# A change to a kernel

A Trainium2 kernel in raw Bass. Each change is traced through the code before it is run; then its result is given, and at the end why.

## The inputs

The reference program's inputs, by name, type and shape:

~~~text
x: float32 [2, 2048, 512]
ctx_1024: float32 [2, 77, 512]
mask_SxS_ik1: int32 [2048, 2048]
mask_BxS2_ik0: int32 [2, 77]
L0_xattn_q_w: float32 [512, 512]
L0_xattn_q_b: float32 [512]
L0_xattn_k_w: float32 [512, 512]
L0_xattn_k_b: float32 [512]
L0_xattn_v_w: float32 [512, 512]
L0_xattn_v_b: float32 [512]
L0_xattn_o_w: float32 [512, 512]
L0_xattn_o_b: float32 [512]
L0_xattn_cq_w: float32 [512, 512]
L0_xattn_cq_b: float32 [512]
L0_xattn_ck_w: float32 [512, 512]
L0_xattn_ck_b: float32 [512]
L0_xattn_cv_w: float32 [512, 512]
L0_xattn_cv_b: float32 [512]
L0_xattn_co_w: float32 [512, 512]
L0_xattn_co_b: float32 [512]
L0_xattn_lin1_w: float32 [512, 2048]
L0_xattn_lin1_b: float32 [2048]
L0_xattn_lin2_w: float32 [2048, 512]
L0_xattn_lin2_b: float32 [512]
L0_xattn_ln1_g: float32 [512]
L0_xattn_ln1_b: float32 [512]
L0_xattn_ln2_g: float32 [512]
L0_xattn_ln2_b: float32 [512]
L0_xattn_ln3_g: float32 [512]
L0_xattn_ln3_b: float32 [512]
L1_xattn_Wq: float32 [512, 1024]
L1_xattn_bq: float32 [1024]
L1_xattn_Wk: float32 [512, 1024]
L1_xattn_bk: float32 [1024]
L1_xattn_Wv: float32 [512, 1024]
L1_xattn_bv: float32 [1024]
L1_xattn_Wo: float32 [1024, 512]
L1_xattn_bo: float32 [512]
L1_xattn_gamma: float32 [512]
L1_xattn_beta: float32 [512]
~~~

## The kernel

This version passes the check below. Parts that the changes do not touch are left out, as marked.

~~~python
from contextlib import ExitStack
import concourse.bass as bass
from concourse import mybir
F32 = mybir.dt.float32
F32R = mybir.dt.float32r
BF16 = mybir.dt.bfloat16
I32 = mybir.dt.int32
ALU = mybir.AluOpType
ACT = mybir.ActivationFunctionType
AX = mybir.AxisListType
P = 128
B, S, D = 2, 2048, 512
TOK = B * S
KC = D // P
H0, HD0 = 16, 32
# ... lines 16 to 22 left out
class Count:
    def __init__(self, sem, step=1, ahead=0):
        self.sem, self.step, self.ahead, self.start = sem, step, ahead, step * ahead
    def done(self, n):
        return n * self.step + self.step * (self.ahead + 1)
    def room(self, n, ring):
        assert ring <= self.ahead
        return n * self.step + self.step * (self.ahead + 1 - ring)
class Banks:
    def __init__(self, psum, ready, read, names):
        self.psum, self.ready, self.read, self.names = psum, ready, read, names
        self.at = {name: n for n, name in enumerate(names)}
        self.per_bank = [len(range(b, len(names), 8)) for b in range(8)]
        assert len(self.at) == len(names) >= 8
# ... lines 37 to 43 left out
    def drained(self, rnd, name):
# ... lines 45 to 60 left out
class Stage:
    def __init__(self, nc, ctx, name):
        self.nc, self.ctx, self.name, self.sems = nc, ctx, name, []
        ctx.push(self.clear)
    def clear(self, failed, *_):
        if failed:
            return
        with self.nc.Block() as block:
            @block.gpsimd
            def _(pool):
                self.nc.clear_and_free_semaphores(self.sems)
    def sb(self, name, shape, dt=F32):
        return self.ctx.enter_context(self.nc.sbuf_tensor(f"{self.name}_{name}", shape, dt))
    def halves(self, name, shape):
        return [self.sb(f"{name}_{h}", shape, F32R) for h in ("hi", "lo")]
    def sem(self, name):
        self.sems.append(self.nc.alloc_semaphore(f"{self.name}_{name}"))
        return self.sems[-1]
    def count(self, name, step=1, ahead=0):
        return Count(self.sem(name), step, ahead)
    def banks(self, psum, names):
        return Banks(psum, self.sem("ready"), [self.sem(f"read{b}") for b in range(8)], names)
def rows_of(m):
# ... lines 84 to 117 stand in the diff
    made = st.sem("made")
    with nc.Block() as block:
        @block.gpsimd
        def _(pool):
            pool.memset(ident[:, :], 0.0).then_inc(made, 1)
            pool.memset(half[:, :], -0.5).then_inc(made, 1)
            pool.memset(ones[:, :], 1.0).then_inc(made, 1)
            pool.wait_ge(made, 3)
            pool.affine_select(out=ident[:, :], in_=ident[:, :], compare_op=ALU.not_equal, fill=1.0,
                               base=0, pattern=[[-1, P]], channel_multiplier=1).then_inc(made, 1)
            pool.wait_ge(made, 4)
    return ident, half, ones
class Tail:
    def __init__(self, st, tiles, residual, out, bias, gain, shift, minus_half, depth=2, bias_in_product=False):
# ... lines 132 to 135 left out
        self.rows = [st.sb(f"row_{n}", [P, D]) for n in ("bias", "gain", "shift")]
# ... lines 137 to 159 left out
    def load_rows(self, sp):
        for row, src in zip(self.rows, self.rows_dram):
            sp.dma_start(row[:, :], src.partition_broadcast(P)).then_inc(self.rows_in.sem, 16)
    def load(self, sp, rnd, t):
        n, k, s = self.tile(rnd, t)
        f, _ = self.residual_place(rnd, t)
        sp.wait_ge(self.var_done.sem, self.var_done.room(n, self.depth))
        sp.dma_start(self.res[f][:, :], self.residual[bass.ds(n * P, P), :]).then_inc(self.res_in[f].sem, 16)
    def start_dve(self, dve):
        dve.sem_inc(self.var_done.sem, self.var_done.start)
    def store(self, sp, rnd, t):
        n, k, s = self.tile(rnd, t)
        sp.wait_ge(self.finished.sem, self.finished.done(n))
        sp.dma_start(self.out[bass.ds(n * P, P), :], self.y[s][:, :]).then_inc(self.stored[s].sem, 16)
    def run_sync(self, sp, rounds, load_x, parts=1, lead=0):
        def round_of(rnd, left):
            for t in range(self.tiles):
# ... lines 177 to 195 stand in the diff
            round_of(rounds - left, left)
        for c in self.stored:
            sp.wait_ge(c.sem, c.done(rounds * (self.tiles // 2) - 1))
    def start_pool(self, pool):
        pool.sem_inc(self.gained.sem, self.gained.start)
        pool.wait_ge(self.rows_in.sem, self.rows_in.done(2))
    def pool_bias(self, pool, rnd, t):
        n, k, s = self.tile(rnd, t)
        f, m = self.residual_place(rnd, t)
        pool.wait_ge(self.res_in[f].sem, self.res_in[f].done(m))
        pool.tensor_tensor(self.res[f][:, :], self.res[f][:, :], self.rows[0][:, :], ALU.add).then_inc(self.biased.sem, 1)
    def dve_sum(self, dve, rnd, t, banks, name, step=None):
# ... lines 208 to 214 left out
        dve.wait_ge(self.gained.sem, self.gained.room(n, 2))
# ... lines 216 to 229 left out
    def dve_norm(self, dve, rnd, t):
        n, k, s = self.tile(rnd, t)
        dve.wait_ge(self.rstd_done.sem, self.rstd_done.done(n))
        dve.tensor_scalar(self.sum[s][:, :], self.sum[s][:, :], self.mean_var[s][:, 0:1], self.rstd[s][:, :],
                          ALU.subtract, ALU.mult).then_inc(self.normed.sem, 1)
    def pool_finish(self, pool, rnd, t):
        n, k, s = self.tile(rnd, t)
        pool.wait_ge(self.normed.sem, self.normed.done(n))
        pool.wait_ge(self.stored[s].sem, self.stored[s].room(k, 1))
        pool.tensor_tensor(self.y[s][:, :], self.sum[s][:, :], self.rows[1][:, :], ALU.mult).then_inc(self.gained.sem, 1)
        pool.wait_ge(self.gained.sem, self.gained.done(n))
        pool.tensor_tensor(self.y[s][:, :], self.y[s][:, :], self.rows[2][:, :], ALU.add).then_inc(self.finished.sem, 1)
def project(nc, psum, ident, x, mask, weights, biases, halves, v_dram, bias_dram, open_max):
    T = 4
    CH = T * P
    BR = S // CH
    ROUNDS = B * BR
    MT = S // P // ROUNDS
    with ExitStack() as ctx:
        st = Stage(nc, ctx, "project")
# ... lines 250 to 254 left out
        brow = st.sb("bv", [P, D])
# ... lines 256 to 277 left out
        with nc.Block() as block:
            @block.sync
            def _(sp):
                for t, src in zip(bcol, biases[:2]):
                    sp.dma_start(t[:, :], src.rearrange("(c p) -> p c", p=P), allow_slow_non_contiguous=True).then_inc(biases_in.sem, 16)
                sp.dma_start(brow[:, :], biases[2].partition_broadcast(P)).then_inc(biases_in.sem, 16)
                def load(r):
                    sp.wait_ge(banks.ready, banks.made_before(r, f"xt{KC - 1}"))
                    sp.dma_start(xn[:, :, :], tokens_of(x, r * CH, T)).then_inc(x_in.sem, 16)
                    for m in range(MT):
                        sp.wait_ge(bias_made.sem, bias_made.room(r * MT + m, MT))
                        sp.dma_start(mi[m][:, :], mask[bass.ds((r * MT + m) * P, P), :]).then_inc(mask_in[m].sem, 16)
                def store(r):
                    for m in range(MT):
                        sp.wait_ge(bias_made.sem, bias_made.done(r * MT + m))
                        sp.dma_start(bias_dram[bass.ds((r * MT + m) * P, P), :], mb[m][:, :]).then_inc(bias_out[m].sem, 16)
# ... lines 294 to 312 left out
                for c in stores:
                    sp.wait_ge(c.sem, c.done(ROUNDS - 1))
# ... lines 315 to 345 left out
            def _(act):
                act.wait_ge(biases_in.sem, biases_in.done(2))
                def one(r):
                    for c in range(KC):
                        act.wait_ge(banks.ready, banks.made(r, f"xt{c}"))
                        act.wait_ge(banks.ready, banks.made_before(r, f"v{T - 1}"))
                        act.activation(xt[0][:, c, :], banks.bank(f"xt{c}"), ACT.Copy).then_inc(xt_hi.sem, 1)
                    for m, n in enumerate("qk"):
                        act.wait_ge(halves_out[m].sem, halves_out[m].room(r, 1))
                        for o in range(KC):
                            act.wait_ge(banks.ready, banks.made(r, f"{n}{o}"))
                            act.activation(out[m][0][:, o, :], banks.bank(f"{n}{o}"), ACT.Identity,
                                                     bias=bcol[m][:, o:o + 1]).then_inc(out_hi.sem, 1)
                rounds(act, one)
# ... lines 360 to 396 left out
def choose_window(nc, psum, ones, open_max, choice):
    NB, NT = S // KEYS, S // P
    with ExitStack() as ctx:
        st = Stage(nc, ctx, "choose")
        is_open = st.sb("is_open", [P, NT * NB])
        rows = st.sb("rows", [P, NB])
        full, empty, which = st.sb("full", [P, NB]), st.sb("empty", [P, NB]), st.sb("which", [P, NB])
# ... lines 404 to 433 left out
            def _(pe):
                pe.wait_ge(step, 1)
                pe.matmul(psum[:, 0, 0:NT * NB], ones[:, :], is_open[:, :], start=True, stop=True).then_inc(counted, 1)
def attend(nc, psum, ident, halves, v_dram, bias_dram, att_dram, sums_dram, blocks, first):
    NK = blocks * KEYS
    G = 4
    NT = S // P
# ... lines 441 to 447 left out
    WS, HEADS = NS // U, SETS * HU
    ROUNDS = B * H0 // HEADS
# ... lines 450 to 457 left out
    with ExitStack() as ctx:
        st = Stage(nc, ctx, f"attend{blocks}")
        bias = st.sb("bias", [P, NT, NK], BF16)
# ... lines 461 to 488 left out
        with nc.Block() as block:
            @block.sync
            def _(sp):
                def load(i, m):
                    sp.wait_ge(scored.sem, scored.room(i * N + ((m + 1) * NS - 1), N))
                    for u in range(HU):
                        row = i * (HEADS * HD0) + (m * HU + u) * HD0
                        for part in range(4):
                            rows = slice(part * HD0, (part + 1) * HD0)
                            sp.dma_start(kst[m][u][rows, :].bitcast(F32), halves[1][part % 2][
                                bass.ds(row, HD0), bass.ds(first * KEYS, NK)]).then_inc(kq_in[m].sem, 16)
                            sp.dma_start(qst[m][u][rows, :].bitcast(F32), halves[0][part // 2][
                                bass.ds(row, HD0), :]).then_inc(kq_in[m].sem, 16)
                def store(i, m):
                    sp.wait_ge(taken.sem, taken.done(i * (N // U) + ((m + 1) * WS - 1)))
                    for u in range(HU):
# ... lines 505 to 507 left out
                        sp.dma_start(sums_dram[bass.ds(head, 1), :],
                                     ao[m][u * MV + HD0:u * MV + HD0 + 1, :]).then_inc(stored[m].sem, 16)
# ... lines 510 to 523 left out
                for m in range(SETS):
                    sp.wait_ge(stored[m].sem, stored[m].done(ROUNDS - 1))
            @block.tensor
            def _(pe):
# ... lines 528 to 531 left out
                def score(i, n):
# ... lines 533 to 535 left out
                    pe.wait_ge(masked.sem, masked.room(i * N + n, 4))
                    pe.matmul(psum[:, n % 4, :], qst[m][u][:, qt * P:(qt + 1) * P],
                                        kst[m][u][:, kb * KEYS:(kb + 1) * KEYS], start=True, stop=True).then_inc(scored.sem, 1)
                def turn(i, n):
                    pe.wait_ge(exped.sem, exped.done(i * N + n))
                    pe.wait_ge(moved.sem, moved.room(i * N + n, 2))
# ... lines 542 to 545 left out
                def weigh(i, n):
# ... lines 547 to 549 left out
                    if k == 0:
                        pe.wait_ge(moved.sem, moved.done(i * N + n + (U - 1)))
                        pe.wait_ge(taken.sem, taken.room(i * (N // U) + w, 2))
# ... lines 553 to 577 left out
            def _(act):
# ... lines 579 to 585 left out
                def move(i, n):
                    j, w, u = n % G, n // U, n % U // G
                    act.wait_ge(turned.sem, turned.done(i * N + n))
                    act.wait_ge(summed.sem, summed.room(i * (N // U * G) + (w * G + (G - 1)), 2 * G))
                    res = psum[:, TOFS + n % 2, :]
                    if blocks == 1:
                        act.activation(pt[w % 2][u][:, :, j * P:(j + 1) * P], res.rearrange("p (c q) -> p c q", q=P),
                                       ACT.Copy).then_inc(moved.sem, 1)
                    else:
                        act.activation(pt[w % 2][u][:, j, :], res, ACT.Copy).then_inc(moved.sem, 1)
# ... lines 596 to 609 left out
            def _(pool):
                for m in range(SETS):
                    pool.sem_inc(stored[m].sem, stored[m].start)
                    for u in range(HU):
                        pool.memset(vh[m][u][:, :, HD0:], 1.0).then_inc(ones_set.sem, 1)
                pool.wait_ge(ones_set.sem, ones_set.done(HEADS - 1))
                pool.wait_ge(fixed_in.sem, fixed_in.done(B))
                with pool.Fori(0, ROUNDS) as i:
                    for m in range(SETS):
                        pool.wait_ge(summed.sem, summed.room(i * (N // U * G) + ((m + 1) * WS * G - 1), N // U * G))
                        pool.sem_inc(passed, 1)
                        for u in range(HU):
                            pool.tensor_copy(vh[m][u][:, :, 0:HD0], v[:, :, :, :].rearrange("p t b n -> p t (b n)")[
                                :, :, bass.ds(i * (HEADS * HV) + (m * HU + u) * HV, HD0)]).then_inc(v_here[m].sem, 1)
            @block.vector
            def _(dve):
# ... lines 626 to 628 left out
                def mask(i, n):
                    _, _, qt, kb = place(n)
                    dve.wait_ge(scored.sem, scored.done(i * N + n))
                    dve.wait_ge(turned.sem, turned.room(i * N + n, PLACES))
# ... lines 633 to 636 left out
                    if n % G == G - 1:
                        g, p = i * (N // G) + n // G, n // G % 4
                        dve.wait_ge(masked.sem, masked.done(i * N + n))
                        if blocks == 1:
                            dve.tensor_scalar(neg[:, p, :], mx[:, p, :], -SCALE, None, ALU.mult).then_inc(shifted.sem, 1)
                        else:
                            dve.tensor_reduce(gmx[:, p:p + 1], mx[:, p, :], AX.X, ALU.max).then_inc(group_max.sem, 1)
                            dve.wait_ge(group_max.sem, group_max.done(g))
                            dve.tensor_scalar(neg[:, p, 0:1], gmx[:, p:p + 1], -SCALE, None, ALU.mult).then_inc(shifted.sem, 1)
                def take(i, n):
                    w, m = n // U, n // NS
                    if w % WS == 0:
                        dve.wait_ge(stored[m].sem, stored[m].room(i, 1))
# ... lines 650 to 655 left out
                            mask(i + (n + SCORE) // N, (n + SCORE) % N)
                        if n % U == U - 1:
                            take(i, n)
                for n in range(SCORE):
                    mask(0, n)
# ... lines 661 to 685 stand in the diff
    ROUNDS = TOK // CH
    HT = P // HD0
# ... lines 688 to 720 stand in the diff
                for sem in banks.read:
                    pe.sem_inc(sem, 1)
                pe.wait_ge(bias_split, 2)
                pe.wait_ge(one_set, 1)
                with pe.Fori(0, ROUNDS // 2) as k:
                    for u in range(2):
                        for t in range(T):
                            pe.wait_ge(banks.read_of(f"y{u}{t}"), banks.free(k, f"y{u}{t}"))
                            for n, h in enumerate(bias_row):
                                pe.matmul(banks.bank(f"y{u}{t}"), one_row[:, :], h[:, :], start=n == 0, stop=False)
                            for c in range(KC):
                                if t == 0:
                                    pe.wait_ge(split.sem, split.done(k * 2 * KC + (u * KC + c)))
                                last = product(pe, banks.bank(f"y{u}{t}"),
                                               [h[:, c, t * P:(t + 1) * P] for h in at[u]],
                                               [h[:, c, :] for h in w], False, c == KC - 1)
                            last.then_inc(banks.ready, 1)
            @block.scalar
            def _(act):
                act.sem_inc(at_hi.sem, at_hi.start)
                act.wait_ge(tail.rows_in.sem, tail.rows_in.done(2))
                act.activation(bias_row[0][:, :], tail.rows[0][0:1, :], ACT.Copy).then_inc(bias_split, 1)
                with act.Fori(0, ROUNDS // 2) as k:
                    for u in range(2):
                        act.wait_ge(banks.ready, banks.made_before(k, f"y{u}{T - 1}"))
                        for c in range(KC):
                            act.wait_ge(divided.sem, divided.done(k * 2 * KC + (u * KC + c)))
                            act.activation(at[u][0][:, c, :], quo[:, c, :], ACT.Copy).then_inc(at_hi.sem, 1)
            @block.vector
            def _(dve):
                tail.start_dve(dve)
# ... lines 752 to 764 stand in the diff
                        dve.tensor_tensor(at[u][1][:, c, :], quo[:, c, :], at[u][0][:, c, :].bitcast(F32),
                                          ALU.subtract).then_inc(split.sem, 1)
                def tails(k, u):
                    for t in range(T):
                        tail.dve_sum(dve, k, u * T + t, banks, f"y{u}{t}")
                        if t > 0:
                            tail.dve_norm(dve, k, u * T + t - 1)
                    tail.dve_norm(dve, k, u * T + T - 1)
                dve.wait_ge(bias_split, 1)
                dve.tensor_tensor(bias_row[1][:, :], tail.rows[0][0:1, :], bias_row[0][:, :].bitcast(F32),
                                  ALU.subtract).then_inc(bias_split, 1)
# ... lines 776 to 785 left out
            def _(pool):
                tail.start_pool(pool)
                pool.memset(one_row[:, :].bitcast(F32), 1.0).then_inc(one_set, 1)
                with pool.Fori(0, ROUNDS // 2) as k:
                    for t in range(2 * T):
                        tail.pool_rstd(pool, k, t)
                        if t > 0:
                            tail.pool_finish(pool, k, t - 1)
                    tail.pool_finish(pool, k, 2 * T - 1)
def cross(nc, psum, consts, name, heads, hd, x, context, ctx_mask, wq, bq, wk, bk, wv, bv, wo, bo, gain, shift,
          out):
    ident, half = consts
    T = 2
    CH = T * P
    ROUNDS = TOK // CH
    BR = ROUNDS // B
# ... lines 802 to 804 left out
    SB, HB = 4, heads // 4
    GB = NG // SB
    NPART = T * SB
    SCALE = float(hd) ** -0.5
    masked = ctx_mask is not None
    parts = [(t, g) for t in range(T) for g in range(SB)]
    with ExitStack() as ctx:
        st = Stage(nc, ctx, name)
        w1, w2 = st.halves("wq", [P, KC, W]), st.halves("wo", [P, NG, D])
        bqc = st.sb("bq", [P, NG])
# ... lines 815 to 823 stand in the diff
              for j in range(0, NG, 2))])
        xn = st.sb("x", [P, T, D])
        xt = st.halves("xt", [P, KC, CH])
        qt = st.halves("q", [P, NG, CH])
        sc = [st.sb(f"scores{t}", [P, heads, CTX]) for t in range(T)]
        mx = [st.sb(f"max{t}", [P, heads]) for t in range(T)]
        total = [st.sb(f"sum_of_weights{t}", [P, heads]) for t in range(T)]
        inv = [st.sb(f"inverse{t}", [P, heads]) for t in range(T)]
        pt = st.sb("weights_t", [CTX, heads, CH])
        vb = st.sb("v_of_batch", [CTX, heads, hd])
        at = st.halves("att_t", [P, NG, CH])
        tail = Tail(st, T, x, out, bo, gain, shift, half)
# ... lines 836 to 844 left out
        def steps(eng, one):
            one(0, True, False, False)
            one(1, True, True, False)
            with eng.Fori(2, ROUNDS) as k:
                one(k, True, True, True)
            one(ROUNDS, False, True, True)
            one(ROUNDS + 1, False, False, True)
        with nc.Block() as block:
            @block.sync
# ... lines 854 to 860 stand in the diff
            @block.tensor
            def _(pe):
                pe.sem_inc(banks.ready, len(banks.names))
                for sem in banks.read:
# ... lines 865 to 935 left out
            def _(act):
                act.wait_ge(fixed_in.sem, fixed_in.done(0))
                def one(k, q, attention, output):
                    if q:
                        for t in range(T):
                            act.wait_ge(banks.ready, banks.made(k, f"x{t}"))
                            act.activation(xt[0][:, :, t * P:(t + 1) * P],
                                           banks.bank(f"x{t}").rearrange("p (c q) -> p c q", q=P),
                                           ACT.Copy).then_inc(xt_hi.sem, 1)
# ... lines 945 to 954 left out
                    if q:
                        for o in range(NG):
                            act.wait_ge(banks.ready, banks.made(k, f"q{o}"))
                            act.activation(qt[0][:, o, :], banks.bank(f"q{o}")[:, 0:CH], ACT.Identity,
                                           bias=bqc[:, o:o + 1]).then_inc(q_hi.sem, 1)
                    if attention:
                        for t, g in parts:
                            act.wait_ge(banks.ready, banks.made(k, f"p{t}{g}"))
                            act.activation(pt[:, g * HB:(g + 1) * HB, t * P:(t + 1) * P],
                                           banks.bank(f"p{t}{g}")[0:CTX, :].rearrange("p (h q) -> p h q", q=P),
                                           ACT.Copy).then_inc(banks.read_of(f"p{t}{g}"), 1)
                        for o in range(NG):
                            act.wait_ge(banks.ready, banks.made(k, f"o{o}"))
                            act.activation(at[0][:, o, :], banks.bank(f"o{o}")[:, 0:CH], ACT.Copy).then_inc(at_hi.sem, 1)
                steps(act, one)
            @block.vector
            def _(dve):
                tail.start_dve(dve)
                def shift_scores(k, n):
# ... lines 974 to 980 left out
                    if masked:
# ... lines 982 to 987 left out
                        dve.tensor_tensor(part, part, top_wide, ALU.subtract).then_inc(shifted.sem, 1)
                    else:
                        dve.tensor_reduce(top, res, AX.X, ALU.max).then_inc(maxed.sem, 1)
                        dve.wait_ge(maxed.sem, maxed.done(m))
                        dve.tensor_tensor(part, res, top_wide, ALU.subtract).then_inc(banks.read_of(name), 1)
                def invert_sum(k, n):
# ... lines 994 to 996 left out
                    dve.reciprocal(inv[t][:, hs], total[t][:, hs]).then_inc(inverted.sem, 1)
                def one(k, q, attention, output):
                    if q:
                        for t in range(T):
                            dve.wait_ge(xt_hi.sem, xt_hi.done(k * T + t))
                            dve.tensor_tensor(xt[1][:, :, t * P:(t + 1) * P],
                                              banks.bank(f"x{t}").rearrange("p (c q) -> p c q", q=P),
                                              xt[0][:, :, t * P:(t + 1) * P].bitcast(F32),
                                              ALU.subtract).then_inc(banks.read_of(f"x{t}"), 1)
# ... lines 1006 to 1014 left out
                    if q:
                        for o in range(NG):
                            dve.wait_ge(q_hi.sem, q_hi.done(k * NG + o))
                            dve.scalar_tensor_tensor(
                                qt[1][:, o, :], banks.bank(f"q{o}")[:, 0:CH], bqc[:, o:o + 1],
                                qt[0][:, o, :].bitcast(F32), ALU.add, ALU.subtract).then_inc(banks.read_of(f"q{o}"), 1)
# ... lines 1021 to 1023 left out
                    if attention:
                        for o in range(NG):
                            dve.wait_ge(at_hi.sem, at_hi.done((k - 1) * NG + o))
                            dve.tensor_tensor(at[1][:, o, :], banks.bank(f"o{o}")[:, 0:CH],
                                              at[0][:, o, :].bitcast(F32), ALU.subtract).then_inc(
# ... lines 1029 to 1031 left out
            def _(pool):
                tail.start_pool(pool)
                def one(k, q, attention, output):
# ... lines 1035 to 1037 left out
                    if attention:
                        pool.wait_ge(banks.ready, banks.made_before(k, f"o{NG - 1}"))
                        pool.sem_inc(tail.passed, 1)
                        pool.tensor_copy(vb[:, :, :], vc[:, bass.ds((k - 1) // BR * heads, heads), :]).then_inc(
                            v_here.sem, 1)
                        for n, (t, g) in enumerate(parts):
                            hs = slice(g * HB, (g + 1) * HB)
                            pool.wait_ge(inverted.sem, inverted.done((k - 1) * NPART + n))
                            pool.tensor_tensor(sc[t][:, hs, :], sc[t][:, hs, :],
                                               inv[t][:, hs].unsqueeze(2).to_broadcast([P, HB, CTX]),
                                               ALU.mult).then_inc(weighted.sem, 1)
                    if output:
                        for t in range(T):
                            tail.pool_rstd(pool, k - 2, t)
# ... lines 1052 to 1063 stand in the diff
        ct = st.sb("ct", [P, KC, B, CTX])
        mi = st.sb("mask", [P, B, CTX], I32)
        loaded, zeroed = st.sem("loaded"), st.sem("zeroed")
        made, read, hi_done, built = st.sem("made"), st.sem("read"), st.sem("hi_done"), st.sem("built")
        loads = [(wks[:, :, :], rows_of(wk)), (wvs[:, :, :], rows_of(wv)),
                 (bkc[:, :], bk.rearrange("(c p) -> p c", p=P)), (bvr[:, :], bv.partition_broadcast(CTX)),
                 (cn[:, :, :], context.rearrange("b s d -> s b d"))]
        if ctx_mask is not None:
            loads.append((mi[:, :, :], ctx_mask.partition_broadcast(P)))
        with nc.Block() as block:
            @block.sync
# ... lines 1075 to 1080 stand in the diff
                    pool.memset(h[:, :, :].bitcast(F32), 0.0).then_inc(zeroed, 1)
                pool.wait_ge(zeroed, 2)
            @block.tensor
            def _(pe):
                pe.wait_ge(loaded, 16 * len(loads))
                for b in range(B):
                    for c in range(KC):
                        last = pe.transpose(psum[:, b, c * CTX:(c + 1) * CTX], cn[:, b, c * P:(c + 1) * P],
                                            ident[0:CTX, 0:CTX])
                    last.then_inc(made, 1)
                pe.wait_ge(read, B)
                for o in range(NG):
                    if o >= 2:
                        pe.wait_ge(built, (o - 1) * B * HG)
                    for c in range(KC):
                        last = pe.matmul(psum[:, 2 + o % 2, 0:B * CTX], wks[:, c, o * P:(o + 1) * P],
                                         ct[:, c, :, :].rearrange("p b s -> p (b s)"), start=c == 0,
                                         stop=c == KC - 1)
                    last.then_inc(made, 1)
                for b in range(B):
                    for g in range(VB):
                        for c in range(KC):
                            last = pe.matmul(psum[0:CTX, 4 + b * VB + g, :], ct[:, c, b, :],
                                             wvs[:, c, g * BANK:(g + 1) * BANK], start=c == 0, stop=c == KC - 1)
                        last.then_inc(made, 1)
            @block.scalar
            def _(act):
                act.wait_ge(zeroed, 2)
                act.wait_ge(loaded, 16 * len(loads))
                for o in range(NG):
                    act.wait_ge(made, B + o + 1)
                    for b in range(B):
                        for h in range(HG):
                            rows = slice(h * hd, (h + 1) * hd)
# ... lines 1115 to 1120 stand in the diff
                dve.wait_ge(loaded, 16 * len(loads))
                for b in range(B):
                    dve.wait_ge(made, b + 1)
                    dve.tensor_copy(ct[:, :, b, :], psum[:, b, 0:KC * CTX].rearrange(
                        "p (c s) -> p c s", s=CTX)).then_inc(read, 1)
                n = 0
                for o in range(NG):
                    dve.wait_ge(hi_done, (o + 1) * B * HG)
                    for b in range(B):
                        for h in range(HG):
# ... lines 1131 to 1133 left out
                            dve.scalar_tensor_tensor(
                                dst, psum[rows, 2 + o % 2, b * CTX:(b + 1) * CTX], bkc[rows, o:o + 1],
                                kd[0][rows, b * NG + o, h * CTX:(h + 1) * CTX].bitcast(F32),
                                ALU.add, ALU.subtract).then_inc(built, 1)
                k = B
                for b in range(B):
                    for g in range(VB):
                        dve.wait_ge(made, B + NG + b * VB + g + 1)
                        hb = BANK // hd
                        dve.tensor_tensor(
                            vc[:, b * heads + g * hb:b * heads + (g + 1) * hb, :],
                            psum[0:CTX, 4 + b * VB + g, :].rearrange("p (h d) -> p h d", d=hd),
                            bvr[:, g * BANK:(g + 1) * BANK].rearrange("p (h d) -> p h d", d=hd),
                            ALU.add).then_inc(read, 1)
                        k += 1
# ... lines 1149 to 1154 stand in the diff
    ident, half = consts
    T = 2
    CH = T * P
    ROUNDS = TOK // CH
    NF = FF // P
    NR = 4
    with ExitStack() as ctx:
        st = Stage(nc, ctx, "feed")
# ... lines 1163 to 1171 left out
        tail = Tail(st, T, x, out, b2, gain, shift, half)
# ... lines 1173 to 1175 left out
        h_hi, h_split = st.count("hidden_hi"), st.count("hidden_split", ahead=NR)
        def steps(eng, one):
            one(0, True, False)
            with eng.Fori(1, ROUNDS) as k:
                one(k, True, True)
            one(ROUNDS, False, True)
        with nc.Block() as block:
# ... lines 1183 to 1189 stand in the diff
            @block.tensor
            def _(pe):
                pe.sem_inc(banks.ready, len(banks.names))
                for sem in banks.read:
                    pe.sem_inc(sem, 1)
# ... lines 1195 to 1230 left out
            def _(act):
                act.wait_ge(b1_in.sem, b1_in.done(0))
                def one(k, x_t, layers):
                    if layers:
                        for o in range(NF):
                            act.wait_ge(banks.ready, banks.made(k, f"h{o}"))
                            act.wait_ge(h_split.sem, h_split.room((k - 1) * NF + o, NR))
                            act.activation(hf[:, o % NR, :], banks.bank(f"h{o}")[:, 0:CH], ACT.Relu,
                                           bias=b1c[:, o:o + 1]).then_inc(banks.read_of(f"h{o}"), 1)
                    if x_t:
                        for t in range(T):
                            act.wait_ge(banks.ready, banks.made(k, f"x{t}"))
                            act.activation(xt[0][:, :, t * P:(t + 1) * P],
                                           banks.bank(f"x{t}").rearrange("p (c q) -> p c q", q=P),
                                           ACT.Copy).then_inc(xt_hi.sem, 1)
                steps(act, one)
            @block.vector
            def _(dve):
                tail.start_dve(dve)
                dve.sem_inc(h_split.sem, h_split.start)
                def one(k, x_t, layers):
                    if layers:
                        dve.wait_ge(banks.ready, banks.made_before(k, f"y{T - 1}"))
                        for o in range(NF):
# ... lines 1255 to 1257 left out
                            dve.tensor_tensor(ht[1][:, o, :], hf[:, o % NR, :], ht[0][:, o, :].bitcast(F32),
                                              ALU.subtract).then_inc(h_split.sem, 1)
                    if x_t:
                        for t in range(T):
                            dve.wait_ge(xt_hi.sem, xt_hi.done(k * T + t))
                            dve.tensor_tensor(xt[1][:, :, t * P:(t + 1) * P],
                                              banks.bank(f"x{t}").rearrange("p (c q) -> p c q", q=P),
                                              xt[0][:, :, t * P:(t + 1) * P].bitcast(F32),
                                              ALU.subtract).then_inc(banks.read_of(f"x{t}"), 1)
# ... lines 1267 to 1273 left out
            def _(pool):
                tail.start_pool(pool)
                with pool.Fori(0, ROUNDS) as r:
                    for t in range(T):
                        tail.pool_bias(pool, r, t)
                    for t in range(T):
                        tail.pool_rstd(pool, r, t)
                    for t in range(T):
                        tail.pool_finish(pool, r, t)
def build(nc, a, out):
    def scratch(name, shape, dt=F32):
        return nc.dram_tensor(name, shape, dt, kind="Internal").ap()
# ... lines 1286 to 1288 left out
    att_dram, sums_dram, inverse_dram = (scratch(n, (B * k, S)) for n, k in (
        ("attention", D), ("weight_sums", H0), ("inverse_sums", H0)))
    x1, x2, x3 = (scratch(f"x_{n}", (TOK, D)) for n in ("joined", "crossed", "fed"))
    x = a["x"].rearrange("b s d -> (b s) d")
    layer = {k[9:]: v for k, v in a.items() if k.startswith("L0_xattn_")}
    second = {k[9:]: v for k, v in a.items() if k.startswith("L1_xattn_")}
    with ExitStack() as ctx:
        psum = ctx.enter_context(nc.psum_tensor("psum", [P, 8, BANK], F32))
        ident, half, ones = make_constants(nc, ctx)
        consts = (ident, half)
        with ExitStack() as inner:
# ... lines 1300 to 1302 left out
            project(nc, psum, ident, x, a["mask_SxS_ik1"], [layer[f"{n}_w"] for n in "qkv"],
                    [layer[f"{n}_b"] for n in "qkv"], halves, v_dram, bias_dram, open_max)
            choose_window(nc, psum, ones, open_max, choice)
            one_block = nc.values_load(choice[:, 0:1], min_val=0, max_val=1)
            block = nc.values_load(choice[:, 1:2], min_val=0, max_val=S // KEYS - 1)
            with nc.If(one_block):
                attend(nc, psum, ident, halves, v_dram, bias_dram, att_dram, sums_dram, 1, block)
# ... lines 1310 to 1317 stand in the diff
        feed(nc, psum, consts, x2, layer["lin1_w"], layer["lin1_b"], layer["lin2_w"], layer["lin2_b"],
             layer["ln3_g"], layer["ln3_b"], x3)
        cross(nc, psum, consts, "second", H1, HD1, x3, a["ctx_1024"], a["mask_BxS2_ik0"], second["Wq"],
              second["bq"], second["Wk"], second["bk"], second["Wv"], second["bv"], second["Wo"], second["bo"],
# ... lines 1322 to 1335 left out
~~~

## The check

Each version is built for the chip and then run in the instruction-level simulator with its race detector on. The run must end, and the outputs must be finite and agree with the reference within bounds. A version can fail by a data race, a semaphore race, a deadlock, NaN or inf, wrong values, a read of memory that it has not written, or a refusal by the build. The simulator fills memory that was never written with NaN and refuses most reads of bytes that still belong to an earlier tile. The race detector takes semaphore waits and drains, with what follows from them, as order. Queue order serves between TensorE's matmuls and transposes, except in the row-tile case below; on another engine it does not order a compute instruction's write after an earlier compute instruction's read, whatever the distance. It also counts as data races, when nothing orders them, two engines on one PSUM bank and 32-partition quadrant, reads included; two matmuls from different row tiles of one tiling mode into one bank and quadrant; and two Pool instructions in which different Q7 cores both read or both write the same 16 partitions, the cores being counted from each operand's start partition. A wait on an engine's compute instruction covers its earlier compute instructions. Most reads of SBUF or PSUM bytes last written under another tensor's name are refused, padding included.

## Change 1, to the kernel above

~~~diff
--- before.py
+++ after.py
@@ -84,34 +84,44 @@
     return m.rearrange("(c p) n -> p c n", p=P)
 def tokens_of(m, first, tiles):
     return m[bass.ds(first, tiles * P), :].rearrange("(t p) n -> p t n", p=P)
+class Splitter:
+    SLOTS = 6
+    def __init__(self, st, jobs):
+        self.jobs = jobs
+        size = int(jobs[0][0].shape[1] * jobs[0][0].shape[2])
+        self.raw = [st.sb(f"raw{s}", [P, size]) for s in range(self.SLOTS)]
+        self.loaded = [st.count(f"raw{s}_loaded", 16) for s in range(self.SLOTS)]
+        self.hi_done, self.split = st.count("raw_hi"), st.count("raw_split")
+    def slot(self, n):
+        return self.raw[n % self.SLOTS][:, :].rearrange("p (a b) -> p a b", b=self.jobs[n][0].shape[2])
+    def sync(self, sp):
+        for n, (src, _, _) in enumerate(self.jobs):
+            if n >= self.SLOTS:
+                sp.wait_ge(self.split.sem, self.split.done(n - self.SLOTS))
+            sp.dma_start(self.slot(n), src).then_inc(self.loaded[n % self.SLOTS].sem, 16)
+    def scalar(self, act):
+        for n, (_, hi, _) in enumerate(self.jobs):
+            loaded = self.loaded[n % self.SLOTS]
+            act.wait_ge(loaded.sem, loaded.done(n // self.SLOTS))
+            act.activation(hi, self.slot(n), ACT.Copy).then_inc(self.hi_done.sem, 1)
+    def vector(self, dve):
+        for n, (_, hi, lo) in enumerate(self.jobs):
+            dve.wait_ge(self.hi_done.sem, self.hi_done.done(n))
+            dve.tensor_tensor(lo, self.slot(n), hi.bitcast(F32), ALU.subtract).then_inc(self.split.sem, 1)
+        dve.wait_ge(self.split.sem, self.split.done(len(self.jobs) - 1))
 def split_weights(nc, name, jobs):
-    SLOTS = 6
-    size = int(jobs[0][0].shape[1] * jobs[0][0].shape[2])
     with ExitStack() as ctx:
-        st = Stage(nc, ctx, name)
-        raw = [st.sb(f"raw{s}", [P, size]) for s in range(SLOTS)]
-        loaded = [st.count(f"raw{s}_loaded", 16) for s in range(SLOTS)]
-        hi_done, split = st.count("raw_hi"), st.count("raw_split")
-        def slot(n):
-            return raw[n % SLOTS][:, :].rearrange("p (a b) -> p a b", b=jobs[n][0].shape[2])
+        splitter = Splitter(Stage(nc, ctx, name), jobs)
         with nc.Block() as block:
             @block.sync
             def _(sp):
-                for n, (src, _, _) in enumerate(jobs):
-                    if n >= SLOTS:
-                        sp.wait_ge(split.sem, split.done(n - SLOTS))
-                    sp.dma_start(slot(n), src).then_inc(loaded[n % SLOTS].sem, 16)
+                splitter.sync(sp)
             @block.scalar
             def _(act):
-                for n, (_, hi, _) in enumerate(jobs):
-                    act.wait_ge(loaded[n % SLOTS].sem, loaded[n % SLOTS].done(n // SLOTS))
-                    act.activation(hi, slot(n), ACT.Copy).then_inc(hi_done.sem, 1)
+                splitter.scalar(act)
             @block.vector
             def _(dve):
-                for n, (_, hi, lo) in enumerate(jobs):
-                    dve.wait_ge(hi_done.sem, hi_done.done(n))
-                    dve.tensor_tensor(lo, slot(n), hi.bitcast(F32), ALU.subtract).then_inc(split.sem, 1)
-                dve.wait_ge(split.sem, split.done(len(jobs) - 1))
+                splitter.vector(dve)
 def make_constants(nc, ctx):
     st = Stage(nc, ctx, "const")
     ident, half, ones = st.sb("ident", [P, P]), st.sb("minus_half", [P, 1]), st.sb("ones", [P, P])
@@ -177,19 +187,19 @@
                 if t % (self.tiles // parts) == 0:
                     p = t * parts // self.tiles + 1 + lead
                     if left is None or p < left * parts:
-                        load_x(rnd * parts + p)
+                        load_x(rnd * parts + p, p % parts)
                 if left != 1 or t + self.depth < self.tiles:
                     self.load(sp, rnd, t + self.depth)
                 self.store(sp, rnd, t)
         for c in self.stored:
             sp.sem_inc(c.sem, c.start)
         self.load_rows(sp)
-        load_x(0)
+        load_x(0, 0)
         for t in range(self.depth):
             self.load(sp, 0, t)
         for p in range(lead):
-            load_x(p + 1)
-        peeled = 1 + lead
+            load_x(p + 1, (p + 1) % parts)
+        peeled = 1 + -(-lead // parts)
         with sp.Fori(0, rounds - peeled) as r:
             round_of(r, None)
         for left in range(peeled, 0, -1):
@@ -661,25 +671,32 @@
                 with dve.Fori(0, ROUNDS - 1) as i:
                     one(i, True)
                 one(ROUNDS - 1, False)
-def invert_sums(nc, sums_dram, inverse_dram):
+def invert_sums(nc, sums_dram, inverse_dram, weight_jobs):
     with ExitStack() as ctx:
         st = Stage(nc, ctx, "invert")
         rows = st.sb("sums", [P, B * H0 * S // P])
         moved, inverted = st.count("moved", 16), st.count("inverted")
+        splitter = Splitter(st, weight_jobs)
+        assert len(weight_jobs) <= splitter.SLOTS
         def flat(m):
             return m.rearrange("h (c q) -> (h c) q", q=B * H0 * S // P)
         with nc.Block() as block:
             @block.sync
             def _(sp):
                 sp.dma_start(rows[:, :], flat(sums_dram)).then_inc(moved.sem, 16)
+                splitter.sync(sp)
                 sp.wait_ge(inverted.sem, inverted.done(0))
                 sp.dma_start(flat(inverse_dram), rows[:, :]).then_inc(moved.sem, 16)
                 sp.wait_ge(moved.sem, moved.done(1))
+            @block.scalar
+            def _(act):
+                splitter.scalar(act)
             @block.vector
             def _(dve):
                 dve.wait_ge(moved.sem, moved.done(0))
                 dve.reciprocal(rows[:, :], rows[:, :]).then_inc(inverted.sem, 1)
-def join(nc, psum, consts, att_dram, inverse_dram, x, out, weight, bias, gain, shift):
+                splitter.vector(dve)
+def join(nc, psum, consts, att_dram, sums_dram, inverse_dram, x, out, weight, bias, gain, shift):
     ident, half = consts
     T = 4
     CH = T * P
@@ -688,33 +705,33 @@
     with ExitStack() as ctx:
         st = Stage(nc, ctx, "join")
         w = st.halves("w", [P, KC, D])
-        split_weights(nc, "join_w", [(rows_of(weight)[:, j:j + 2, :], w[0][:, j:j + 2, :], w[1][:, j:j + 2, :])
+        invert_sums(nc, sums_dram, inverse_dram, [(rows_of(weight)[:, j:j + 2, :], w[0][:, j:j + 2, :], w[1][:, j:j + 2, :])
                                      for j in range(0, KC, 2)])
-        raw, inv = st.sb("att", [P, KC, CH]), st.sb("inverse", [P, KC, CH])
+        raw, inv = ([st.sb(f"{n}{u}", [P, KC, CH]) for u in range(2)] for n in ("att", "inverse"))
         quo = st.sb("quotient", [P, KC, CH])
         at = [st.halves(f"att_t{s}", [P, KC, CH]) for s in range(2)]
         tail = Tail(st, 2 * T, x, out, bias, gain, shift, half, depth=4, bias_in_product=True)
         one_row, bias_row = st.sb("one_row", [1, P], F32R), st.halves("bias_row", [1, D])
         bias_split, one_set = st.sem("bias_row_split"), st.sem("one_row_set")
         banks = st.banks(psum, [f"y{u}{t}" for u in range(2) for t in range(T)])
-        a_in = st.count("att_in", 16 * (1 + HT))
-        divided = st.count("divided", ahead=KC)
+        a_in = [st.count(f"att_in{u}", 16 * (1 + HT)) for u in range(2)]
+        divided = st.count("divided", ahead=2 * KC)
         at_hi = st.count("att_t_hi", ahead=KC)
         split = st.count("att_t_split", ahead=1)
         with nc.Block() as block:
             @block.sync
             def _(sp):
                 RB = ROUNDS // B
-                def load(r):
-                    sp.wait_ge(divided.sem, divided.room(r * KC + (KC - 1), KC))
+                def load(r, u):
+                    sp.wait_ge(divided.sem, divided.room(r * KC + (KC - 1), 2 * KC))
                     cols = bass.ds(r % RB * CH, CH)
-                    sp.dma_start(raw[:, :, :], att_dram.rearrange("(c p) q -> p c q", p=P)[
-                        :, bass.ds(r // RB * KC, KC), cols]).then_inc(a_in.sem, 16)
+                    sp.dma_start(raw[u][:, :, :], att_dram.rearrange("(c p) q -> p c q", p=P)[
+                        :, bass.ds(r // RB * KC, KC), cols]).then_inc(a_in[u].sem, 16)
                     for h in range(HT):
-                        sp.dma_start(inv[h * HD0:(h + 1) * HD0, :, :], inverse_dram.rearrange(
+                        sp.dma_start(inv[u][h * HD0:(h + 1) * HD0, :, :], inverse_dram.rearrange(
                             "(c h) q -> h c q", h=HT)[h, bass.ds(r // RB * KC, KC), cols].partition_broadcast(
-                                HD0)).then_inc(a_in.sem, 16)
-                tail.run_sync(sp, ROUNDS // 2, load, parts=2, lead=1)
+                                HD0)).then_inc(a_in[u].sem, 16)
+                tail.run_sync(sp, ROUNDS // 2, load, parts=2, lead=2)
             @block.tensor
             def _(pe):
                 pe.sem_inc(banks.ready, len(banks.names))
@@ -752,13 +769,13 @@
                 dve.sem_inc(divided.sem, divided.start)
                 dve.sem_inc(split.sem, split.start)
                 def ready(k, u):
-                    dve.wait_ge(a_in.sem, a_in.done(k * 2 + u))
+                    dve.wait_ge(a_in[u].sem, a_in[u].done(k))
                     for c in range(KC):
                         n = k * 2 * KC + (u * KC + c)
                         dve.wait_ge(at_hi.sem, at_hi.room(n, KC))
                         if c == 0:
                             dve.wait_ge(split.sem, split.done(n - 1))
-                        dve.tensor_tensor(quo[:, c, :], raw[:, c, :], inv[:, c, :], ALU.mult).then_inc(divided.sem, 1)
+                        dve.tensor_tensor(quo[:, c, :], raw[u][:, c, :], inv[u][:, c, :], ALU.mult).then_inc(divided.sem, 1)
                     for c in range(KC):
                         n = k * 2 * KC + (u * KC + c)
                         dve.wait_ge(at_hi.sem, at_hi.done(n))
@@ -815,9 +832,8 @@
         kd = st.halves("k", [P, B * NG, HG * CTX])
         vc = st.sb("v", [CTX, B * heads, hd])
         mrow = st.sb("mask_row", [P, B, CTX])
-        cross_context(nc, psum, ident, name, heads, hd, context, ctx_mask, wk, bk, wv, bv, kd, vc, mrow)
         rows = 1024 // W
-        split_weights(nc, f"{name}_w", [
+        cross_context(nc, psum, ident, name, heads, hd, context, ctx_mask, wk, bk, wv, bv, kd, vc, mrow, [
             *((rows_of(wq)[:, j:j + rows, :], w1[0][:, j:j + rows, :], w1[1][:, j:j + rows, :])
               for j in range(0, KC, rows)),
             *((rows_of(wo)[:, j:j + 2, :], w2[0][:, j:j + 2, :], w2[1][:, j:j + 2, :])
@@ -854,7 +870,7 @@
             def _(sp):
                 sp.dma_start(bqc[:, :], bq.rearrange("(c p) -> p c", p=P), allow_slow_non_contiguous=True).then_inc(
                     fixed_in.sem, 16)
-                def load(r):
+                def load(r, _):
                     sp.wait_ge(banks.ready, banks.made_before(r, f"x{T - 1}"))
                     sp.dma_start(xn[:, :, :], tokens_of(x, r * CH, T)).then_inc(x_in.sem, 16)
                 tail.run_sync(sp, ROUNDS, load, lead=2)
@@ -1052,12 +1068,14 @@
                         for t in range(T):
                             tail.pool_finish(pool, k - 2, t)
                 steps(pool, one)
-def cross_context(nc, psum, ident, name, heads, hd, context, ctx_mask, wk, bk, wv, bv, kd, vc, mrow):
+def cross_context(nc, psum, ident, name, heads, hd, context, ctx_mask, wk, bk, wv, bv, kd, vc, mrow,
+                  weight_jobs):
     W = heads * hd
     NG, HG = W // P, P // hd
     VB = W // BANK
     with ExitStack() as ctx:
         st = Stage(nc, ctx, f"{name}_context")
+        splitter = Splitter(st, weight_jobs)
         wks, wvs = st.sb("wk", [P, KC, W]), st.sb("wv", [P, KC, W])
         bkc, bvr = st.sb("bk", [P, NG]), st.sb("bv", [CTX, W])
         cn = st.sb("c", [CTX, B, D])
@@ -1075,6 +1093,7 @@
             def _(sp):
                 for dst, src in loads:
                     sp.dma_start(dst, src, allow_slow_non_contiguous=True).then_inc(loaded, 16)
+                splitter.sync(sp)
             @block.gpsimd
             def _(pool):
                 for h in kd:
@@ -1115,6 +1134,7 @@
                             act.activation(kd[0][rows, b * NG + o, h * CTX:(h + 1) * CTX],
                                            psum[rows, 2 + o % 2, b * CTX:(b + 1) * CTX], ACT.Identity,
                                            bias=bkc[rows, o:o + 1]).then_inc(hi_done, 1)
+                splitter.scalar(act)
             @block.vector
             def _(dve):
                 dve.wait_ge(zeroed, 2)
@@ -1149,6 +1169,7 @@
                 if ctx_mask is not None:
                     dve.tensor_scalar(mrow[:, :, :], mi[:, :, :], 0.0, -BIG, ALU.is_equal, ALU.mult).then_inc(read, 1)
                     k += 1
+                splitter.vector(dve)
                 dve.wait_ge(read, k)
                 dve.wait_ge(built, n)
 def feed(nc, psum, consts, x, w1, b1, w2, b2, gain, shift, out):
@@ -1183,7 +1204,7 @@
             @block.sync
             def _(sp):
                 sp.dma_start(b1c[:, :], b1.rearrange("(c p) -> p c", p=P), allow_slow_non_contiguous=True).then_inc(b1_in.sem, 16)
-                def load(r):
+                def load(r, _):
                     sp.wait_ge(banks.ready, banks.made_before(r, f"x{T - 1}"))
                     sp.dma_start(xn[:, :, :], tokens_of(x, r * CH, T)).then_inc(x_in.sem, 16)
                 tail.run_sync(sp, ROUNDS, load, lead=1)
@@ -1310,8 +1331,7 @@
             with nc.Else():
                 attend(nc, psum, ident, halves, v_dram, bias_dram, att_dram, sums_dram,
                        S // KEYS, 0)
-        invert_sums(nc, sums_dram, inverse_dram)
-        join(nc, psum, consts, att_dram, inverse_dram, x, x1, layer["o_w"], layer["o_b"], layer["ln1_g"], layer["ln1_b"])
+        join(nc, psum, consts, att_dram, sums_dram, inverse_dram, x, x1, layer["o_w"], layer["o_b"], layer["ln1_g"], layer["ln1_b"])
         cross(nc, psum, consts, "cross", H0, HD0, x1, a["ctx_1024"], None, layer["cq_w"], layer["cq_b"],
               layer["ck_w"], layer["ck_b"], layer["cv_w"], layer["cv_b"], layer["co_w"], layer["co_b"],
               layer["ln2_g"], layer["ln2_b"], x2)
~~~

### Trace

1. The diff, hunk by hunk.
   - `Splitter`: the body of `split_weights` becomes a class with six raw slots, `loaded[s]`, `hi_done` and `split`.
   - `run_sync`: `load_x` gets a second argument `p % parts`, and `peeled` becomes `1 + -(-lead // parts)`.
   - `invert_sums`: gains a splitter, a ScalarE program and weight jobs.
   - `join`: calls `invert_sums` for its weights, doubles `raw` and `inv`, splits `a_in` in two, sets `divided` to `ahead=2 * KC`, and uses `lead=2`.
   - `join` `ready`: indexes `a_in[u]`, `raw[u]`, `inv[u]`.
   - `cross`, `cross_context`: the weight split moves into the context block, on SP, ScalarE and VectorE.
   - `cross`, `feed`: `load(r, _)`.
   - `build`: drops the separate `invert_sums` call.

2. `Splitter`. Job n goes to slot n % 6, and SP waits `split.done(n - 6)`, which is n - 5 subtractions, before it reuses a slot. Job 6 waits for split >= 1. VectorE subtracts job 0 only after `hi_done.done(0)`, so that value covers ScalarE's read of slot 0 as well as VectorE's. ScalarE then waits `loaded[0]` for 32. Could that 32 mix two transfers in flight? The Trainium skill's DMA page warns about two DMAs sharing a semaphore. Here the second starts only after split 1, which follows the full 16, so they never overlap. The arithmetic is that of the deleted lines.

3. `run_sync` with `parts=1`. `feed` has lead 1, so peeled is 2; `cross` has lead 2, so peeled is 3. Both equal the old `1 + lead`. The second argument is 0 and is ignored.

4. `run_sync` in `join`. TOK is 4096 and CH is 512, so ROUNDS is 8, the call gets 4 rounds, and there are 8 tiles. Prologue: `load_x(0, 0)`, four residual loads, then `load_x(1, 1)` and `load_x(2, 0)`. Peeled is 1 + 1 = 2. In a round, t = 0 gives p = 3 and t = 4 gives p = 4. Round 0 loads 3 (u 1) and 4 (u 0); round 1 loads 5 and 6; round 2 with left 2 requires p < 4 and loads 7 only; round 3 requires p < 2 and loads none. Chunks 0 to 7 are each loaded once, and since `rnd * 2` is even, `p % 2` is the chunk's parity.

5. Does a load overwrite a buffer still being read? The wait is `divided.room(r * KC + (KC - 1), 2 * KC)` = 4r + 3 + (8 + 1 - 8) = 4r + 4, and `divided.start` is 8. So 4r - 4 real multiplications are needed. For r = 0 and 1 the start value suffices. For r = 2 the wait is 12, which is four multiplications, all of chunk 0. For r = 5 it is 24, sixteen multiplications, chunks 0 to 3. For r = 7 it is 32, twenty-four, chunks 0 to 5. Each load to `raw[u]` thus follows every VectorE read of chunk r - 2, the buffer's previous user. ScalarE's `divided.done(n)` is n + 9 against start 8, so it still means n + 1 multiplications.

6. Can the deeper prefetch block SP ahead of something VectorE needs? Before, the load in the prologue was chunk 1 and needed chunk 0 divided; now chunk 1 waits for nothing further and chunk 2 needs chunk 0. Round 0 at t = 0 previously loaded 2 after chunk 1; it now loads 3 after chunk 1. At t = 4 it loaded 3 after chunk 2; it now loads 4 after chunk 2. The required division is the same at each program point, while the data arrives a chunk earlier. For the prologue, VectorE's chunk 0 needs `a_in[0]` at 80, from load 0 already issued; `at_hi` starts at 4, `split.done(-1)` is 1 and its start is 1. The bias-row split before it needs only `load_rows`, issued first. The VectorE loop lines 776 to 785 are left out, but no SP wait at any point asks for more division than the earlier one did. No cycle arises.

7. `a_in[u]`. HT is 128 / 32 = 4, so each load is five DMAs of 16, or 80. `a_in[u].done(k)` is 80k + 80. Chunk 0 raises `a_in[0]` to 80 and chunk 2 to 160, for k = 1; chunk 7 takes `a_in[1]` to 320, for k = 3. Could chunk 2's increments satisfy the wait for chunk 0? Load 2 starts after chunk 0 has been divided, which itself follows the wait for 80. Loads 0 and 1 can be in flight together, and they have separate semaphores, which is why the split is needed and sufficient. `at[u]` already has two members, so the unseen calls use u of 0 or 1.

8. First writers. `raw[u]` is filled by one DMA over all partitions. `inv[u]` is filled by four DMAs of 32 partitions each. All five are in the count before VectorE reads. Both multiplication inputs start at partition 0, so they share a quadrant. The generator unpacks into two lists of two tensors, with distinct names `att0`, `att1`, `inverse0`, `inverse1`.

9. `invert_sums`. The weight is [128, 2, 512] for j = 0 and 2, so two jobs, under the assertion's 6, and `splitter.sync` does not wait. SP issues the sums load, two weight loads, then waits on `inverted`, stores, and waits `moved.done(1)` = 32. VectorE waits 16 before the reciprocal. The second `moved` DMA follows `inverted`, so the 16 is unambiguous. ScalarE writes `w[0]`; VectorE subtracts after `hi_done` and ends with a wait on the last split. `w` belongs to `join`'s stage and is allocated before the call, outliving it. `inverse_dram` is complete before the block ends, and `join`'s loads are in the next block.

10. `cross_context` order. SP issues all `loads` first, then weights. ScalarE's split follows its key activations, VectorE's follows its key, value and mask work. Could eight jobs deadlock? With W = 1024, rows is 1, giving 4 + 4 jobs; job 6 waits for split 1. VectorE reaches it after work that depends only on `loads`, PE and ScalarE's earlier instructions; ScalarE reaches job 0 after `made` values from PE, which needs `read` and `built` from VectorE's earlier instructions. None needs job 6. With W = 512 there are four jobs and no slot wait.

11. Data in that block. The splitter touches raw slots and `w1`, `w2`; no other instruction there names them. No PSUM access is added. Each job is 1024 words per partition (rows * W, or 2 * 512), so a slot is written in full before it is read. ScalarE's last high half is covered by VectorE's `hi_done` waits, and VectorE ends on its last split, then `read` and `built`.

12. Space. `join` grows by 16 KiB: weights 16, `raw` and `inv` 32, `quo` 8, `at` 32, plus rows, residual tiles and small tensors, far under the roughly 208 KiB in the Trainium skill's SBUF page. In `cross_context` the values use banks `4 + b * VB + g`, so VB is at most 2 and W at most 1024. There `wk` and `wv` take 32 KiB, `bv` 4, `cn` 4, `ct` at most 4, the mask about 1, slots 24: near 70 KiB. The main part of `cross`, at that W, holds over the same persistent tensors `qt` 16, `at` 16, `xt` 8, `xn` 4, `pt` at 1 KiB per head, scores and the tail, so it is of similar or larger size. With CTX 128 and 16 heads, keys 32, values 8 and weights 64 make about 175 KiB in the context. It fits.

13. Weighing. No fault is found. The riskiest new access is SP's load of chunk r into `raw[u]` and `inv[u]` two chunks ahead; `divided.room(r * KC + (KC - 1), 2 * KC)` orders it behind chunk r - 2, and `a_in[u].done(k)` keeps the arrivals apart. The residue of risk is in the lines left out, mainly the VectorE loop in `join`. The forecast is a pass.

Verdict before the run: it passes the check (chance of passing: 91 in 100).

### Result

The version passed the check.

## Why change 1 passed

A near version failed with a semaphore race:

~~~text
SemaphoreRace: DVE (I-8778) waits for semaphore $128 join_att_in >= 80, which can be met by SP (I-8235) (incremented it to 16), SP (I-8236) (incremented it to 32), SP (I-8237) (incremented it to 48), SP (I-8238) (incremented it to 64), SP (I-8239) (incremented it to 80) and also by SP (I-8249) (incremented it to 96), SP (I-8250) (incremented it to 112), SP (I-8251) (incremented it to 128), SP (I-8252) (incremented it to 144), SP (I-8253) (incremented it to 160): on hardware the wait may pass after either.
~~~

From that version to this one:

~~~diff
--- before.py
+++ after.py
@@ -715,5 +715,5 @@
         bias_split, one_set = st.sem("bias_row_split"), st.sem("one_row_set")
         banks = st.banks(psum, [f"y{u}{t}" for u in range(2) for t in range(T)])
-        a_in = st.count("att_in", 16 * (1 + HT))
+        a_in = [st.count(f"att_in{u}", 16 * (1 + HT)) for u in range(2)]
         divided = st.count("divided", ahead=2 * KC)
         at_hi = st.count("att_t_hi", ahead=KC)
@@ -727,9 +727,9 @@
                     cols = bass.ds(r % RB * CH, CH)
                     sp.dma_start(raw[u][:, :, :], att_dram.rearrange("(c p) q -> p c q", p=P)[
-                        :, bass.ds(r // RB * KC, KC), cols]).then_inc(a_in.sem, 16)
+                        :, bass.ds(r // RB * KC, KC), cols]).then_inc(a_in[u].sem, 16)
                     for h in range(HT):
                         sp.dma_start(inv[u][h * HD0:(h + 1) * HD0, :, :], inverse_dram.rearrange(
                             "(c h) q -> h c q", h=HT)[h, bass.ds(r // RB * KC, KC), cols].partition_broadcast(
-                                HD0)).then_inc(a_in.sem, 16)
+                                HD0)).then_inc(a_in[u].sem, 16)
                 tail.run_sync(sp, ROUNDS // 2, load, parts=2, lead=2)
             @block.tensor
@@ -770,5 +770,5 @@
                 dve.sem_inc(split.sem, split.start)
                 def ready(k, u):
-                    dve.wait_ge(a_in.sem, a_in.done(k * 2 + u))
+                    dve.wait_ge(a_in[u].sem, a_in[u].done(k))
                     for c in range(KC):
                         n = k * 2 * KC + (u * KC + c)
~~~

The easiest place to break is the deeper prefetch in `join`. With `ahead=2 * KC`, `divided.start` is 8, and `load(1, 1)` waits for `divided.room(7, 8)` = 8, so loads 0 and 1 can both be in flight before anything is divided. The old kernel's start was 4 and its load 1 also waited for 8, so all of chunk 0 was divided first. That wait let one `a_in` count serve.

The near version kept one `a_in` beside the deeper prefetch. Its message lists five increments to 80 (SP I-8235 to I-8239) and five to 160 (I-8249 to I-8253), likely loads 0 and 1, both able to meet DVE's `>= 80`. The passing line is `a_in = [st.count(f"att_in{u}", 16 * (1 + HT)) for u in range(2)]`, read by `dve.wait_ge(a_in[u].sem, a_in[u].done(k))`. On one member, load r is issued only after chunk r - 2 is divided, which follows that chunk's own wait.

Buffer reuse holds by the same `divided.room(r * KC + (KC - 1), 2 * KC)`. The deciding rule, that a wait must not be reachable by two unordered sets of increments, is in the message; the Trainium skill's DMA page gives its ground: one semaphore per in-flight slot.

The trace in hindsight. The forecast was right. Step 7 decided it: "Loads 0 and 1 can be in flight together, and they have separate semaphores", exactly what the near version lacked; step 5 supplies the order between loads that share a buffer. Step 10 is too narrow in one clause, without harm: VectorE and ScalarE also wait for Pool's `zeroed`, which Pool's memsets raise without need of the splitter. The counts 4r + 4, 80k + 80, the final 320 and the chunk order 0 to 7 recount correctly.

Step 6 rested partly on VectorE's left-out loop, and step 12 on guessed sizes such as a context of 128; the pass settles both for deadlock and space in the simulated build. The near version's behaviour on a chip is not run.

To carry over. When a change deepens a DMA prefetch so that a second load no longer waits for use of the first, check that the wait for one load's arrival cannot be met by the other's increments: here each of the loads in flight together has its own arrival semaphore, and the next load on that semaphore is ordered after the wait for the previous arrival or after all of that arrival's increments.
